# A change to a kernel

A Trainium2 kernel in raw Bass. Each change is traced through the code before it is run; then its result is given, and at the end why.

## The inputs

The reference program's inputs, by name, type and shape:

~~~text
x: float32 [64, 128, 512]
adj: float32 [128, 128]
L0_gnn_bias: float32 [128]
L1_gnn_bias: float32 [512]
L2_gnn_bias: float32 [512]
L3_gnn_W_lang: float32 [512, 512]
L3_gnn_W_grav: float32 [512, 512]
L3_gnn_W_V: float32 [512, 512]
L3_gnn_W_O: float32 [512, 512]
L3_gnn_gate_logit: float32 []
L3_gnn_log_sigma: float32 []
~~~

## The kernel

This version passes the check below. Parts that the changes do not touch are left out, as marked.

~~~python
import concourse.bass as bass
from concourse import mybir
from contextlib import ExitStack
F32 = mybir.dt.float32
F16 = mybir.dt.float16
ALU = mybir.AluOpType
ACT = mybir.ActivationFunctionType
AX = mybir.AxisListType
def gnn_kernel(nc, x, adj, bias0, bias1, bias2, w_lang, w_grav, w_v, w_o, gate_logit, log_sigma, out):
    NB, L, N = x.shape
    P = 128
    assert L == P
    T = N // P
    G = 4
    NG = NB // G
# ... lines 16 to 21 left out
    XN_SCALE = 2.0 ** 8
    ADJ_SCALE = 2.0 ** 10
    W1_SCALE = 2.0 ** 8
    XW_SCALE = 2.0 ** 6
# ... lines 26 to 30 left out
    with ctx:
        ctx.enter_context(nc.allow_non_contiguous_dma(reason="biases of one element per partition"))
        def sb(name, shape, dt):
            return ctx.enter_context(nc.sbuf_tensor(name, shape, dt))
        def sem(name):
            return ctx.enter_context(nc.semaphore(name))
        bank = [ctx.enter_context(nc.psum_tensor(f"bank{i}", [P, N], F32)) for i in range(8)]
        ident = sb("ident", [P, P], F32)
        ones = sb("ones", [P, P], F32)
# ... lines 40 to 42 left out
        adj_off = sb("adj_off", [P, P], F32)
        adj_s = sb("adj_s", [P, P], F32)
        adj_hi = sb("adj_hi", [P, P], F16)
        adj_lo = sb("adj_lo", [P, P], F16)
# ... lines 47 to 63 left out
        x_hi = sb("x_hi", [P, G, N], F16)
        x_lo = sb("x_lo", [P, G, N], F16)
        xw_hi = sb("xw_hi", [P, 2, N], F16)
        xw_lo = sb("xw_lo", [P, 2, N], F16)
        t_sb = sb("t_sb", [P, G, N], F32)
        y_f = sb("y_f", [P, G, N], F32)
        y_hi = sb("y_hi", [P, G, N], F16)
        y_lo = sb("y_lo", [P, G, N], F16)
        h_two = [sb("h_sb0", [P, G, N], F32), sb("h_sb1", [P, G, N], F32)]
# ... lines 73 to 83 left out
        expo = sb("expo", [P, N], F32)
        a_g = sb("a_g", [P, N], F32)
# ... lines 86 to 88 left out
        k_g = sb("k_g", [P, N], F32)
# ... lines 90 to 98 left out
        rstd = sb("rstd", [P, 5, G], F32)
        nmr = sb("nmr", [P, 4, G], F32)
# ... lines 101 to 105 left out
        coef = sb("coef", [P, 2, G], F32)
        xa = [x_in, xb]
        sqr = t_sb
        xn_f = y_f
        xn_hi, xn_lo = y_hi, y_lo
        ss = sb("ss", [P, G * T], F32)
        ssm = sb("ssm", [P, G * T], F32)
        rs = sb("rs", [P, 5, G * T], F32)
        s_sb = h_two[0]
        work = t3
        a_sb = o_sb
        w_stage = [y_f, t_sb, xb, x_in]
        wot = yt_hi[:, :, :, :].rearrange("p a t n -> p (a t n)").bitcast(F32).rearrange(
            "p (t n) -> p t n", t=T)
        prod_f = yt_lo[:, :, :, :].rearrange("p a t n -> p (a t n)").bitcast(F32).rearrange(
            "p (t n) -> p t n", t=T)
# ... lines 122 to 127 stand in the diff
        xa_in = [sem("xa_in0"), sem("xa_in1")]
        squared = sem("squared")
        x_turned = sem("x_turned")
        ss_done = sem("ss_done")
        rs_link = sem("rs_link")
        rs_sqrt = sem("rs_sqrt")
        rb_done = sem("rb_done")
        xn_done = sem("xn_done")
        xnhi_done = sem("xnhi_done")
        xnlo_done = sem("xnlo_done")
        sim_done = sem("sim_done")
        w_in = sem("w_in")
        s_copied = sem("s_copied")
        s_turned = sem("s_turned")
        s_mirrored = sem("s_mirrored")
# ... lines 143 to 165 left out
        xwhi_done = sem("xwhi_done")
        xwlo_done = sem("xwlo_done")
# ... lines 168 to 170 left out
        dve_link = sem("dve_link")
# ... lines 172 to 174 left out
        norm_ready = sem("norm_ready")
        yhi_done = sem("yhi_done")
        yf_done = sem("yf_done")
        ylo_done = sem("ylo_done")
        h_done = sem("h_done")
# ... lines 180 to 186 left out
        gram_done = sem("gram_done")
        sq_ready = sem("sq_ready")
        pe_bc = sem("pe_bc")
        dist_done = sem("dist_done")
        exp_done = sem("exp_done")
        ag_done = sem("ag_done")
        cg_ready = sem("cg_ready")
        cl_ready = sem("cl_ready")
        kg_done = sem("kg_done")
        k_done = sem("k_done")
        t3_done = sem("t3_done")
        st3_done = sem("st3_done")
        o_done = sem("o_done")
        out_sent = sem("out_sent")
        pool_link = sem("pool_link")
        RS_LINKS, DG_LINKS = 6, 9
# ... lines 203 to 209 stand in the diff
        GRAM_BANK = bank[6]
        BC_BANK = bank[7]
        MIX_N, WIDE_N, TR_N = 3 * G, 2 * T + 2 * G, T + 1
        mix_of = lambda layer, g, b: MIX_N * g + G * layer + b
        GRAV, LANG = 0, 1
        yt_of = lambda which, g, j: WIDE_N * g + T * which + j
        u_of = lambda g, b: WIDE_N * g + 2 * T + b
        ku_of = lambda g, b: WIDE_N * g + 2 * T + G + b
        def stages_before(i):
            if isinstance(i, int):
                return min(i, NG), max(i - 1, 0), max(i - 2, 0)
            return i, i - 1, i - 2
        def r_of(i, what):
            order = ["ln0", "ln3", "ln1", "lang", "ln2"]
            if isinstance(i, int):
                fronts, backs, tails = stages_before(i)
                here = {"ln0": i < NG, "ln1": i < NG, "ln2": i < NG, "lang": 1 <= i <= NG, "ln3": i >= 2}
                return 3 * fronts + backs + tails + [w for w in order if here[w]].index(what)
            return 5 * i - 3 + order.index(what)
        LINKS = (3 * 5, 17, 6)
        def links_before(i):
            if isinstance(i, int):
# ... lines 232 to 234 left out
        def bcast_mid(ap, n):
            return ap.rearrange("p (a m) -> p a m", a=1).to_broadcast([P, n, ap.shape[1]])
        def bcast_last(ap, m):
            return ap.rearrange("p (n a) -> p n a", a=1).to_broadcast([P, ap.shape[1], m])
        def tiles(ap):
            return ap.rearrange("p (t m) -> p t m", t=T)
        block = ctx.enter_context(nc.Block())
        @block.sync
        def _(eng):
# ... lines 244 to 254 left out
            with eng.Fori(1, NG // 2) as pair:
                for u in range(2):
                    eng.wait_ge(xn_done, (2 * pair + u - 1) * G)
                    eng.wait_ge(x_turned, (2 * pair + u - 1) * G)
                    load_xa(2 * pair + u, u)
# ... lines 260 to 281 left out
            with eng.Fori(2, NG - 1) as i:
                next_x(i + 1)
                store(i - 2)
            for g in range(NG - 3, NG):
                store(g)
            eng.wait_ge(out_sent, 16 * NG)
        @block.tensor
        def _(eng):
            def product3(dst, a_hi, a_lo, b_hi, b_lo, start, stop):
                eng.matmul(dst, a_hi, b_hi, start=start, stop=False)
                eng.matmul(dst, a_hi, b_lo, start=False, stop=False)
                return eng.matmul(dst, a_lo, b_hi, start=False, stop=stop)
            def turn_x(q, u, b, loads=0, first=False):
# ... lines 295 to 298 left out
                for t in range(T):
                    c = slice(t * P, (t + 1) * P)
                    last = eng.transpose(XT_BANK[b % 2][:, c], xa[u][:, b, c], ident[:, :])
                last.then_inc(x_turned, 1)
            def spread_norms(q, u, b, first=False):
# ... lines 304 to 307 left out
                for t in range(T):
                    c = b * T + t
                    last = eng.transpose(RB_BANK[b % 2][:, t * P:(t + 1) * P],
                                         rs[:, 3 + u, c:c + 1].to_broadcast([P, P]), ident[:, :])
                last.then_inc(rb_done, 1)
            def similarity(q, b, first=False, end=False):
                eng.wait_ge(xnlo_done, q * G + b + 1)
                eng.wait_ge(xnhi_done, q * G + b + 1)
                for t in range(T):
                    c = slice(t * P, (t + 1) * P)
                    r = slice(t * P, N)
                    last = product3(S_BANK[t][:, t * P:N], xn_hi[:, b, c], xn_lo[:, b, c],
                                    xn_hi[:, b, r], xn_lo[:, b, r], start=first, stop=end)
                last.then_inc(sim_done, 1)
# ... lines 322 to 339 left out
            with eng.Fori(0, NG // 2 - 1) as pair:
                sim_group(2 * pair + 1, 1, loads=pair + 2)
                sim_group(2 * pair + 2, 0, loads=pair + 2)
            sim_group(NG - 1, 1, end=True)
            for i in range(1, T):
                for j in range(i):
                    eng.wait_ge(s_copied, j + 1)
                    last = eng.transpose(bank[4 + i][:, j * P:(j + 1) * P], s_sb[:, j, i * P:(i + 1) * P], ident[:, :])
                last.then_inc(s_turned, 1)
            eng.wait_ge(w_in, 64)
            eng.wait_ge(s_copied, T)
            for f in range(T):
                if f >= 2:
                    eng.wait_ge(wot_done, f - 1)
                for e in range(T):
                    last = eng.transpose(bank[f % 2][:, e * P:(e + 1) * P],
                                         w_stage[3][:, f, e * P:(e + 1) * P], ident[:, :])
                last.then_inc(wot_turned, 1)
            eng.wait_ge(wot_done, T)
            k = 0
            for lhs, rhs in ((w_stage[1], w_stage[1]), (w_stage[0], w_stage[0]), (w_stage[2], wot)):
                for d in range(T):
                    if k >= 2:
                        eng.wait_ge(prod_hi, k - 1)
                    for e in range(T):
                        last = eng.matmul(bank[2 + k % 2][:, :], lhs[:, e, d * P:(d + 1) * P], rhs[:, e, :],
                                          start=(e == 0), stop=(e == T - 1))
                    last.then_inc(prod_done, 1)
                    k += 1
            eng.wait_ge(a_done, T)
            for t in range(T):
                for s in range(T):
                    last = eng.matmul(bank[4][:, t:t + 1], a_sb[:, s, t * P:(t + 1) * P], ones[:, 0:1],
                                      start=(s == 0), stop=(s == T - 1))
            last.then_inc(dg_done, 1)
            eng.wait_ge(dg_link, DG_LINKS)
            eng.wait_ge(s_mirrored, T - 1)
            for t in range(T):
                last = eng.transpose(bank[5][:, t * P:(t + 1) * P], dcol[:, 4, t:t + 1].to_broadcast([P, P]), ident[:, :])
            last.then_inc(db_done, 1)
            def xw(g, b, first=False):
# ... lines 381 to 391 stand in the diff
                if not first:
                    eng.wait_ge(mix_used, m - 1)
            def spread(g, b, first=False):
                n = G * g + b
                eng.wait_ge(xwlo_done, n + 1)
                mix_bank(mix_of(0, g, b), first)
                for t in range(T):
                    c = slice(t * P, (t + 1) * P)
                    last = product3(MIX_BANK[b % 2][:, :], xw_hi[:, b % 2, c], xw_lo[:, b % 2, c],
                                    an_hi[:, t, :], an_lo[:, t, :], start=(t == 0), stop=(t == T - 1))
                last.then_inc(pe_mix, 1)
            def mix(layer, g, b):
                eng.wait_ge(yhi_done, 2 * G * g + G * (layer - 1) + b + 1)
                eng.wait_ge(ylo_done, 2 * G * g + G * (layer - 1) + b + 1)
                mix_bank(mix_of(layer, g, b))
                product3(MIX_BANK[b % 2][:, :], w1_hi[:, :], w1_lo[:, :], y_hi[:, b, :], y_lo[:, b, :],
                         start=True, stop=True).then_inc(pe_mix, 1)
            def turn_h(g, par, j, first=False):
                if j == 0:
                    eng.wait_ge(h_done, G * (g + 1))
                if not first:
                    eng.wait_ge(tr_used, TR_N * g + j - (j > 0))
                for b in range(G):
                    last = eng.transpose(TR_BANK[j % 2][:, b * P:(b + 1) * P], h_two[par][:, b, j * P:(j + 1) * P],
                                         ident[:, :])
                last.then_inc(pe_tr, 1)
# ... lines 418 to 420 left out
            def yt(which, g, j, first=False):
# ... lines 422 to 426 left out
                for d in range(T):
                    last = product3(WIDE_BANK[j % 2][:, :], p_hi[:, d, c], p_lo[:, d, c], ht_hi[:, d, :], ht_lo[:, d, :],
                                    start=(d == 0), stop=(d == T - 1))
                last.then_inc(pe_wide, 1)
            def grams(which, g, first=False):
                eng.wait_ge(wide_used, yt_of(which, g, T - 1) + 1)
                if not first:
                    eng.wait_ge(gram_done, 2 * g + which)
                for b in range(G):
                    c = slice(b * P, (b + 1) * P)
                    for j in range(T):
                        last = product3(GRAM_BANK[:, c], yt_hi[:, which, j, c], yt_lo[:, which, j, c],
                                        ht_hi[:, j, c], ht_lo[:, j, c], start=(j == 0), stop=(j == T - 1))
                last.then_inc(pe_gram, 1)
            def u_product(g, b):
                wide_bank(u_of(g, b))
                c = slice(b * P, (b + 1) * P)
                for d in range(T):
                    last = product3(WIDE_BANK[b % 2][:, :], ht_hi[:, d, c], ht_lo[:, d, c], m_hi[:, d, :], m_lo[:, d, :],
                                    start=(d == 0), stop=(d == T - 1))
                last.then_inc(pe_wide, 1)
            def spread_column(which, g):
# ... lines 449 to 451 left out
                else:
                    eng.wait_ge(norm_ready, r_of(g + 1, "lang") + 1)
                    eng.wait_ge(dist_done, g + 1)
                for b in range(G):
                    col = (sq[:, 0, b:b + 1], rstd[:, 4, b:b + 1])[which]
                    last = eng.transpose(BC_BANK[:, b * P:(b + 1) * P], col.to_broadcast([P, P]), ident[:, :])
                last.then_inc(pe_bc, 1)
            def turn_k(g):
                eng.wait_ge(k_done, g + 1)
                for b in range(G):
                    c = slice(b * P, (b + 1) * P)
                    last = eng.transpose(TR_BANK[0][:, c], k_sb[:, c], ident[:, :])
                last.then_inc(pe_tr, 1)
            def ku(g, b):
                eng.wait_ge(tr_used, TR_N * (g + 1))
                wide_bank(ku_of(g, b))
                c = slice(b * P, (b + 1) * P)
                product3(WIDE_BANK[b % 2][:, :], kt_hi[:, c], kt_lo[:, c], u_hi[:, b, :], u_lo[:, b, :],
                         start=True, stop=True).then_inc(pe_wide, 1)
            def iteration(i, par, front=True, back=True, tail=True):
# ... lines 472 to 479 stand in the diff
                    if tail and b == 0:
                        turn_k(c)
                    if tail and b > 0:
                        ku(c, b - 1)
                    if back:
                        for j in TURNS[b]:
                            turn_h(g, 1 - par, j, first=first_back and j < 2)
                    if front and b + 2 < G:
                        xw(i, b + 2)
                if tail:
                    ku(c, G - 1)
                if back:
                    for j in range(T):
                        yt(GRAV, g, j, first=first_back and j < 2)
                if front:
                    mix(1, i, 0)
                    mix(1, i, 1)
                if back:
# ... lines 498 to 501 left out
                if back:
# ... lines 503 to 512 left out
                if back:
# ... lines 514 to 517 left out
                if back:
# ... lines 519 to 524 left out
            iteration(0, 0, back=False, tail=False)
            iteration(1, 1, tail=False)
            with eng.Fori(1, NG // 2) as pair:
                iteration(2 * pair, 0)
                iteration(2 * pair + 1, 1)
            iteration(NG, 0, front=False)
            iteration(NG + 1, 1, front=False, back=False)
        @block.scalar
        def _(eng):
# ... lines 534 to 541 left out
            def split_hi(q, b, first=False):
# ... lines 543 to 545 left out
                eng.activation(xn_hi[:, b, :], xn_f[:, b, :], ACT.Copy).then_inc(xnhi_done, 1)
# ... lines 547 to 559 left out
            with eng.Fori(1, NG - 1) as q:
                norm_group(q)
            norm_group(NG - 1, end=True)
            eng.wait_ge(sim_done, NB)
            for t in range(T):
                eng.activation(s_sb[:, t, t * P:N], S_BANK[t][:, t * P:N], ACT.Copy,
                               scale=1.0 / (XN_SCALE * XN_SCALE * NB)).then_inc(s_copied, 1)
            for i in range(1, T):
                eng.wait_ge(s_turned, i)
                eng.activation(s_sb[:, i, 0:i * P], bank[4 + i][:, 0:i * P], ACT.Copy).then_inc(s_mirrored, 1)
            for f in range(T):
                eng.wait_ge(wot_turned, f + 1)
                eng.activation(wot[:, :, f * P:(f + 1) * P], tiles(bank[f % 2][:, :]), ACT.Copy).then_inc(wot_done, 1)
            k = 0
            for dst, scale in ((pg_hi, P_SCALE), (pl_hi, P_SCALE), (m_hi, M_SCALE)):
                for d in range(T):
# ... lines 576 to 578 left out
                    eng.activation(prod_f[:, k % T, :], bank[2 + k % 2][:, :], ACT.Copy, scale=scale).then_inc(anhi_done, 1)
                    eng.activation(dst[:, d, :], bank[2 + k % 2][:, :], ACT.Copy, scale=scale).then_inc(prod_hi, 1)
                    k += 1
            eng.wait_ge(dg_link, 1)
            eng.activation(dcol[:, 1, :], dcol[:, 0, :], ACT.Sqrt).then_inc(dg_sqrt, 1)
            for t in range(T):
                eng.wait_ge(anf_done, t + 1)
                eng.activation(an_hi[:, t, :], an_f[:, t, :], ACT.Copy).then_inc(anhi_done, 1)
            eng.preload_act_table_set("natural_log_exp_and_others")
            eng.wait_ge(small_in, 96)
            eng.activation(gate[:, 2:3], gate[:, 0:1], ACT.Exp, scale=-1.0).then_inc(gate_exp, 1)
            eng.activation(gate[:, 3:4], gate[:, 1:2], ACT.Exp, scale=-2.0).then_inc(gate_exp, 1)
            def x_split(g, b, first=False):
                if b == 0:
                    eng.wait_ge(x3_in, 16 * (g + 1))
                if not first:
                    eng.wait_ge(pe_xw, G * (g - 1) + b + 1)
                eng.activation(x_hi[:, b, :], x_in[:, b, :], ACT.Copy).then_inc(xhi_done, 1)
            def xw_split(g, b, first=False):
# ... lines 598 to 604 stand in the diff
                eng.wait_ge(var_ready, k + 1)
                src = half_var[:, row, :] if row < 4 else sq_h[:, :]
                eng.activation(ln_v[:, row, :], src, ACT.Ln, scale=-2.0).then_inc(act_link, 1)
                eng.wait_ge(act_link, k + 1)
                eng.activation(r0[:, row, :], ln_v[:, row, :], ACT.Exp, scale=-0.5).then_inc(r0_ready, 1)
            def y_split(layer, i):
                eng.wait_ge(norm_ready, r_of(i, f"ln{layer}") + 1)
                for b in range(G):
                    eng.activation(y_hi[:, b, :], t_sb[:, b, :], ACT.Identity, bias=nmr[:, layer, b:b + 1],
                                   scale=rstd[:, layer, b:b + 1]).then_inc(yhi_done, 1)
            def turned_split(dst, k, j, scale):
                eng.wait_ge(pe_tr, k + 1)
                eng.activation(dst, TR_BANK[j % 2][:, :], ACT.Copy, scale=scale).then_inc(trhi_done, 1)
# ... lines 618 to 624 stand in the diff
                    xw_split(i, 0, first_front)
                    xw_split(i, 1, first_front)
                for b in range(G):
                    if tail and b == 0:
                        turned_split(kt_hi[:, :], TR_N * c + T, 0, K_SCALE)
                    if back:
                        for j in TURNS[b]:
# ... lines 632 to 637 stand in the diff
                    wide_split(yt_hi[:, GRAV, 0, :], yt_of(GRAV, g, 0), 0, 1.0 / P_SCALE)
                if front:
                    y_split(0, i)
                if back:
                    wide_split(yt_hi[:, GRAV, 1, :], yt_of(GRAV, g, 1), 1, 1.0 / P_SCALE)
                if tail:
                    root_of(i, "ln3")
                if back:
                    for j in range(2, T):
                        wide_split(yt_hi[:, GRAV, j, :], yt_of(GRAV, g, j), j, 1.0 / P_SCALE)
                if tail:
                    eng.wait_ge(norm_ready, r_of(i, "ln3") + 1)
                    if not (isinstance(i, int) and i == 2):
                        eng.wait_ge(out_sent, 16 * c)
                    for b in range(G):
                        eng.activation(o_sb[:, b, :], t3[:, b, :], ACT.Identity, bias=nmr[:, 3, b:b + 1],
                                       scale=rstd[:, 3, b:b + 1]).then_inc(o_done, 1)
                if front:
                    root_of(i, "ln1")
                if back:
                    eng.wait_ge(pe_gram, 2 * g + GRAV + 1)
                    eng.activation(gram[:, GRAV, :], GRAM_BANK[:, :], ACT.Copy, scale=-2.0).then_inc(gram_done, 1)
                    wide_split(yt_hi[:, LANG, 0, :], yt_of(LANG, g, 0), 0, 1.0 / P_SCALE)
                if front:
                    y_split(1, i)
                if back:
                    wide_split(yt_hi[:, LANG, 1, :], yt_of(LANG, g, 1), 1, 1.0 / P_SCALE)
                    wide_split(yt_hi[:, LANG, 2, :], yt_of(LANG, g, 2), 2, 1.0 / P_SCALE)
                    eng.wait_ge(dist_done, g + 1)
                    eng.activation(expo[:, :], dist[:, :], ACT.Exp, scale=gate[:, 5:6]).then_inc(exp_done, 1)
                    wide_split(yt_hi[:, LANG, 3, :], yt_of(LANG, g, 3), 3, 1.0 / P_SCALE)
                    wide_split(u_hi[:, 0, :], u_of(g, 0), 0, 1.0 / M_SCALE)
                    eng.wait_ge(pe_gram, 2 * g + LANG + 1)
                    eng.activation(gram[:, LANG, :], GRAM_BANK[:, :], ACT.Copy).then_inc(gram_done, 1)
                    root_of(i, "lang")
# ... lines 673 to 698 stand in the diff
                eng.wait_ge(squared, q * G + b + 1)
                if b == 0 and not (isinstance(q, int) and q == 0):
                    eng.wait_ge(rs_link, q * RS_LINKS)
                eng.tensor_reduce(ss[:, b * T:(b + 1) * T], tiles(sqr[:, b, :]), AX.X, ALU.add).then_inc(ss_done, 1)
            def norms(q, u, meanwhile=None):
                k = [0]
                def link(ins):
                    k[0] += 1
                    ins.then_inc(rs_link, 1)
                    if k[0] < RS_LINKS:
                        eng.wait_ge(rs_link, q * RS_LINKS + k[0])
                eng.wait_ge(ss_done, G * (q + 1))
                link(eng.tensor_scalar(ssm[:, :], ss[:, :], 1e-24, None, ALU.max))
                if meanwhile:
                    meanwhile()
# ... lines 714 to 717 left out
                link(eng.tensor_scalar(rs[:, 2, :], rs[:, 2, :], -0.5 * XN_SCALE, 1.5 * XN_SCALE, ALU.mult, ALU.add))
# ... lines 719 to 740 left out
            with eng.Fori(0, NG // 2 - 1) as pair:
                norm_group(2 * pair + 1, 1)
                norm_group(2 * pair + 2, 0)
            norm_group(NG - 1, 1, end=True)
# ... lines 745 to 758 left out
            with eng.Fori(1, TOP_ROUNDS) as r:
# ... lines 760 to 776 left out
            dg(eng.tensor_scalar(dcol[:, 0, :], bank[4][:, 0:T], 2.0 ** -110, None, ALU.max))
            dg(eng.tensor_scalar(dcol[:, 6, :], bank[4][:, 0:T], 0.0, None, ALU.is_gt))
# ... lines 779 to 782 left out
            dg(eng.tensor_scalar(dcol[:, 3, :], dcol[:, 3, :], -0.5, 1.5, ALU.mult, ALU.add))
# ... lines 784 to 789 left out
            for t in range(T):
                eng.scalar_tensor_tensor(out=an_f[:, t, :], in0=a_sb[:, t, :], scalar=dcol[:, 5, t:t + 1],
                                         in1=bank[5][:, :], op0=ALU.mult, op1=ALU.mult).then_inc(anf_done, 1)
# ... lines 793 to 795 left out
            eng.wait_ge(gate_exp, 2)
            eng.tensor_scalar(gate[:, 4:5], gate[:, 2:3], 1.0, None, ALU.add).then_inc(gate_done, 1)
            eng.tensor_scalar(gate[:, 5:6], gate[:, 3:4], -0.5, None, ALU.mult).then_inc(gate_done, 1)
            eng.wait_ge(gate_done, 2)
            eng.reciprocal(gate[:, 6:7], gate[:, 4:5]).then_inc(gate_done, 1)
            eng.wait_ge(gate_done, 3)
            eng.tensor_scalar(gate[:, 7:8], gate[:, 6:7], -1.0, 1.0, ALU.mult, ALU.add).then_inc(gate_done, 1)
            eng.wait_ge(gate_done, 4)
            def iteration(i, par, front=True, back=True, tail=True):
                g, c = i - 1, i - 2
                base = links_before(i)
                k = [0]
                def link(ins):
                    k[0] += 1
                    ins.then_inc(dve_link, 1)
# ... lines 811 to 826 stand in the diff
                def measure(layer, b):
                    eng.wait_ge(mix_used, mix_of(layer, i, b) + 1)
                    eng.bn_stats(stats[:, layer, b, :], t_sb[:, b, :]).then_inc(stat_done, 1)
                def two_sums(layer, b):
                    add_up(layer, b)
                    add_up(layer, b + 1)
                    measure(layer, b)
                    measure(layer, b + 1)
                def refine(row, what, source):
                    eng.wait_ge(r0_ready, r_of(i, what) + 1)
                    link(eng.tensor_tensor(r_t[:, row, :], r0[:, row, :], r0[:, row, :], ALU.mult))
                    link(eng.tensor_tensor(r_t[:, row, :], r_t[:, row, :], source, ALU.mult))
                    return eng.scalar_tensor_tensor(out=rstd[:, row, :], in0=r_t[:, row, :], scalar=1.5,
                                                    in1=r0[:, row, :], op0=ALU.add, op1=ALU.mult)
                def layer_norm(layer):
                    what = f"ln{layer}"
                    if layer < 3:
                        eng.wait_ge(stat_done, mix_of(layer, i, G - 1) + 1)
                    else:
                        eng.wait_ge(st3_done, G * c + G)
                    eng.memset(held[:, 1:2], 0.0)
                    for b in range(G):
                        ins = eng.bn_aggr(mv[:, layer, b, :], stats[:, layer, b, :])
                    link(ins)
                    eng.tensor_scalar(half_var[:, layer, :], mv[:, layer, :, 1], LN_EPS, -0.5, ALU.add, ALU.mult).then_inc(var_ready, 1)
                    link(refine(layer, what, half_var[:, layer, :]))
# ... lines 853 to 863 stand in the diff
                                             op0=ALU.mult, op1=ALU.subtract).then_inc(tr_used, 1)
                def wide_rest(dst, hi, k, j, scale):
                    eng.wait_ge(widehi_done, (WIDE_N - G) * g + k + 1)
                    eng.scalar_tensor_tensor(out=dst, in0=WIDE_BANK[j % 2][:, :], scalar=scale, in1=hi,
                                             op0=ALU.mult, op1=ALU.subtract).then_inc(wide_used, 1)
                def yt_rest(which, j):
                    wide_rest(yt_lo[:, which, j, :], yt_hi[:, which, j, :], T * which + j, j, 1.0 / P_SCALE)
                def u_rest(b):
                    wide_rest(u_lo[:, b, :], u_hi[:, b, :], 2 * T + b, b, 1.0 / M_SCALE)
                def squares(which):
                    eng.wait_ge(gram_done, 2 * g + which + 1)
                    link(eng.tensor_tensor(tiles(diag[:, :]), tiles(gram[:, which, :]), bcast_mid(ident[:, :], G), ALU.mult))
                    ins = eng.tensor_reduce(sq[:, which, :], tiles(diag[:, :]), AX.X, ALU.add)
                    if which == GRAV:
                        ins.then_inc(sq_ready, 1)
# ... lines 879 to 881 left out
                def last_sum(b):
                    w = ku_of(c, b)
                    eng.wait_ge(pe_wide, w + 1)
                    if not (isinstance(i, int) and i == 2):
                        eng.wait_ge(o_done, G * (c - 1) + b + 1)
                    eng.scalar_tensor_tensor(out=t3[:, b, :], in0=WIDE_BANK[b % 2][:, :], scalar=1.0 / K_SCALE,
                                             in1=h_two[par][:, b, :], op0=ALU.mult, op1=ALU.add).then_inc(wide_used, 1)
# ... lines 889 to 893 left out
                if tail:
                    eng.wait_ge(cl_ready, c + 1)
                    link(eng.tensor_tensor(tiles(k_l[:, :]), tiles(a_l[:, :]), bcast_last(coef[:, 1, :], P), ALU.mult))
                    eng.wait_ge(kg_done, c + 1)
                    eng.tensor_tensor(k_sb[:, :], k_l[:, :], k_g[:, :], ALU.add).then_inc(k_done, 1)
                for b in range(G):
                    if front:
                        add_up(0, b)
                        measure(0, b)
                    if tail and b == 0:
                        turned_rest(kt_lo[:, :], kt_hi[:, :], TR_N * c + T, 0, K_SCALE)
                    if tail and b > 0:
                        last_sum(b - 1)
                    if back:
                        for j in TURNS[b]:
                            turned_rest(ht_lo[:, j, :], ht_hi[:, j, :], TR_N * g + j, j, 1.0)
                    if front and b + 2 < G:
                        xw_rest(b + 2)
                if tail:
                    last_sum(G - 1)
                if front:
# ... lines 915 to 923 stand in the diff
                    layer_norm(3)
                if back:
                    yt_rest(GRAV, 2)
                    yt_rest(GRAV, 3)
                if front:
                    two_sums(1, 0)
                    two_sums(1, 2)
                    layer_norm(1)
# ... lines 932 to 940 stand in the diff
                    link(eng.scalar_tensor_tensor(out=diag[:, :], in0=BC_BANK[:, :], scalar=-0.5, in1=gram[:, GRAV, :],
                                                  op0=ALU.mult, op1=ALU.add))
                    link(eng.scalar_tensor_tensor(out=tiles(dist[:, :]), in0=bcast_last(sq[:, 0, :], P), scalar=-0.5,
                                                  in1=tiles(diag[:, :]), op0=ALU.mult, op1=ALU.add))
                    eng.tensor_scalar(dist[:, :], dist[:, :], 0.0, None, ALU.max).then_inc(dist_done, 1)
                    yt_rest(LANG, 2)
                    yt_rest(LANG, 3)
                    eng.wait_ge(ag_done, g + 1)
                    link(eng.tensor_reduce(deg[:, 0, :], tiles(a_g[:, :]), AX.X, ALU.add))
                    link(eng.tensor_scalar(deg_c[:, 0, :], deg[:, 0, :], NORM_EPS, None, ALU.max))
                    link(eng.reciprocal(inv_deg[:, 0, :], deg_c[:, 0, :]))
                    eng.tensor_scalar(coef[:, 0, :], inv_deg[:, 0, :], gate[:, 7:8], None, ALU.mult).then_inc(cg_ready, 1)
                    u_rest(0)
                    squares(LANG)
                    eng.tensor_scalar(sq_h[:, :], sq[:, 1, :], NORM_EPS * NORM_EPS, -0.5, ALU.max, ALU.mult).then_inc(var_ready, 1)
                    link(eng.scalar_tensor_tensor(out=tiles(a_l[:, :]), in0=tiles(gram[:, LANG, :]), scalar=0.0,
                                                  in1=bcast_mid(adj_off[:, :], G), op0=ALU.max, op1=ALU.mult))
                    link(refine(4, "lang", sq_h[:, :]))
                    eng.tensor_copy(r_t[:, 4, 0:1], rstd[:, 4, 0:1]).then_inc(norm_ready, 1)
                    if front:
                        two_sums(2, 0)
                    u_rest(1)
# ... lines 963 to 971 stand in the diff
                    link(eng.tensor_reduce(deg[:, 1, :], tiles(a_l[:, :]), AX.X, ALU.add))
                    link(eng.tensor_tensor(deg_r[:, :], deg[:, 1, :], rstd[:, 4, :], ALU.mult))
                    link(eng.tensor_scalar(deg_c[:, 1, :], deg_r[:, :], NORM_EPS, None, ALU.max))
                    link(eng.reciprocal(inv_deg[:, 1, :], deg_c[:, 1, :]))
                    eng.scalar_tensor_tensor(out=coef[:, 1, :], in0=inv_deg[:, 1, :], scalar=gate[:, 6:7],
                                             in1=rstd[:, 4, :], op0=ALU.mult, op1=ALU.mult).then_inc(cl_ready, 1)
                    u_rest(3)
                elif front:
# ... lines 980 to 988 stand in the diff
            iteration(1, 1, tail=False)
            iteration(2, 0)
            iteration(3, 1)
            with eng.Fori(2, NG // 2) as pair:
                iteration(2 * pair, 0)
                iteration(2 * pair + 1, 1)
            iteration(NG, 0, front=False)
            iteration(NG + 1, 1, front=False, back=False)
        @block.gpsimd
        def _(eng):
            eng.memset(zeros[:, :], 0.0).then_inc(const_set, 1)
            eng.memset(ones[:, :], 1.0).then_inc(const_set, 1)
            eng.wait_ge(const_set, 2)
            eng.affine_select(out=ident[:, :], in_=zeros[:, :], compare_op=ALU.not_equal, fill=1.0, base=0,
                              pattern=[[-1, P]], channel_multiplier=1).then_inc(const_set, 1)
            eng.affine_select(out=not_eye[:, :], in_=ones[:, :], compare_op=ALU.not_equal, fill=0.0, base=0,
# ... lines 1005 to 1009 left out
            with eng.Fori(0, NG) as q:
# ... lines 1011 to 1029 left out
            made(eng.tensor_tensor(adj_off[:, :], adj_sb[:, :], not_eye[:, :], ALU.mult))
            made(eng.tensor_scalar(adj_s[:, :], adj_sb[:, :], ADJ_SCALE, 0.0, ALU.mult, ALU.add))
            made(eng.tensor_copy(adj_hi[:, :], adj_s[:, :]))
            eng.tensor_tensor(adj_lo[:, :], adj_s[:, :], adj_hi[:, :], ALU.subtract).then_inc(adj_made, 1)
            made(eng.tensor_tensor(w1_f[:, :], adj_sb[:, :], adj_sb[:, :], ALU.mult))
            made(eng.tensor_tensor(w1_f[:, :], w1_f[:, :], ident[:, :], ALU.add))
            made(eng.tensor_scalar(w1_f[:, :], w1_f[:, :], W1_SCALE, 0.0, ALU.mult, ALU.add))
            made(eng.tensor_copy(w1_hi[:, :], w1_f[:, :]))
            eng.tensor_tensor(w1_lo[:, :], w1_f[:, :], w1_hi[:, :], ALU.subtract).then_inc(adj_made, 1)
            k2 = 0
            for hi, lo in ((pg_hi, pg_lo), (pl_hi, pl_lo), (m_hi, m_lo)):
                for d in range(T):
                    eng.wait_ge(prod_hi, k2 + 1)
                    eng.tensor_tensor(lo[:, d, :], prod_f[:, k2 % T, :], hi[:, d, :], ALU.subtract).then_inc(prod_lo, 1)
                    k2 += 1
            def x_rest(g, b, first=False):
                if not first:
                    eng.wait_ge(mix_used, mix_of(0, g - 1, b) + 1)
                eng.wait_ge(xhi_done, G * g + b + 1)
# ... lines 1049 to 1077 stand in the diff
_INS = ['x', 'adj', 'L0_gnn_bias', 'L1_gnn_bias', 'L2_gnn_bias', 'L3_gnn_W_lang', 'L3_gnn_W_grav', 'L3_gnn_W_V',
        'L3_gnn_W_O', 'L3_gnn_gate_logit', 'L3_gnn_log_sigma']
_OUT = (64, 128, 512)
def kernel(**inputs):
    import numpy as np
    import concourse.bacc as bacc
    from concourse.bass_utils import run_bass_kernel_spmd as run
    nc = bacc.Bacc("TRN2", target_bir_lowering=False, num_devices=1)
    arrays, args = {}, []
    for name in _INS:
        a = np.asarray(inputs[name])
        if a.ndim == 0:
            a = a.reshape(1, 1)
        a = np.ascontiguousarray(a)
        arrays[f"in_{name}"] = a
        args.append(nc.dram_tensor(f"in_{name}", a.shape, mybir.dt.from_np(a.dtype), kind="ExternalInput").ap())
# ... lines 1094 to 1097 left out
~~~

## The check

Each version is built for the chip and then run in the instruction-level simulator with its race detector on. The run must end, and the outputs must be finite and agree with the reference within bounds. A version can fail by a data race, a semaphore race, a deadlock, NaN or inf, wrong values, a read of memory that it has not written, or a refusal by the build. The simulator fills memory that was never written with NaN and refuses most reads of bytes that still belong to an earlier tile.

## Change 1, to the kernel above

~~~diff
--- before.py
+++ after.py
@@ -122,6 +122,7 @@
         an_f = prod_f
         top8 = sb("top8", [P, T, 8], F32)
         held = sb("held", [P, 2], F32)
+        pool_held = sb("pool_held", [P, 1], F32)
         dcol = sb("dcol", [P, 8, T], F32)
         const_set = sem("const_set")
         small_in = sem("small_in")
@@ -203,7 +204,7 @@
         S_BANK = bank[0:4]
         XT_BANK = [bank[4], bank[7]]
         RB_BANK = [bank[5], bank[6]]
-        XW_BANK = bank[0]
+        XW_BANK = [bank[0], bank[6]]
         MIX_BANK = [bank[1], bank[2]]
         WIDE_BANK = [bank[3], bank[4]]
         TR_BANK = [bank[5], bank[7]]
@@ -381,11 +382,13 @@
                 n = G * g + b
                 eng.wait_ge(xhi_done, n + 1)
                 eng.wait_ge(xlo_done, n + 1)
-                if not first:
-                    eng.wait_ge(xwlo_done, n)
+                if b >= 2:
+                    eng.wait_ge(xwlo_done, n - 1)
+                if b == 1 and not first:
+                    eng.wait_ge(gram_done, 2 * (g - 1))
                 for t in range(T):
                     c = slice(t * P, (t + 1) * P)
-                    last = product3(XW_BANK[:, c], x_hi[:, b, c], x_lo[:, b, c], adj_hi[:, :], adj_lo[:, :],
+                    last = product3(XW_BANK[b % 2][:, c], x_hi[:, b, c], x_lo[:, b, c], adj_hi[:, :], adj_lo[:, :],
                                     start=True, stop=True)
                 last.then_inc(pe_xw, 1)
             def mix_bank(m, first=False):
@@ -472,8 +475,8 @@
                 g, c = i - 1, i - 2
                 first_front, first_back = front and not back and not tail, back and not tail
                 if front:
-                    xw(i, 0, first=first_front)
-                    xw(i, 1)
+                    xw(i, 0)
+                    xw(i, 1, first=not tail)
                 for b in range(G):
                     if front:
                         spread(i, b, first=first_front and b < 2)
@@ -598,7 +601,7 @@
                 eng.wait_ge(pe_xw, G * g + b + 1)
                 if not first:
                     eng.wait_ge(pe_mix, mix_of(0, g, b - 2) + 1 if b >= 2 else mix_of(0, g - 1, b + 2) + 1)
-                eng.activation(xw_hi[:, b % 2, :], XW_BANK[:, :], ACT.Copy, scale=XW_SCALE / ADJ_SCALE).then_inc(xwhi_done, 1)
+                eng.activation(xw_hi[:, b % 2, :], XW_BANK[b % 2][:, :], ACT.Copy, scale=XW_SCALE / ADJ_SCALE).then_inc(xwhi_done, 1)
             def root_of(i, what):
                 row = {"ln0": 0, "ln1": 1, "ln2": 2, "ln3": 3, "lang": 4}[what]
                 k = r_of(i, what)
@@ -618,7 +621,10 @@
             def wide_split(dst, w, j, scale):
                 eng.wait_ge(pe_wide, w + 1)
                 eng.activation(dst, WIDE_BANK[j % 2][:, :], ACT.Copy, scale=scale).then_inc(widehi_done, 1)
-            def iteration(i, front=True, back=True, tail=True, prep=True):
+            def h_row(par, b):
+                eng.activation(h_two[par][:, b, :], t_sb[:, b, :], ACT.Identity, bias=nmr[:, 2, b:b + 1],
+                               scale=rstd[:, 2, b:b + 1]).then_inc(h_done, 1)
+            def iteration(i, par, front=True, back=True, tail=True, prep=True):
                 g, c = i - 1, i - 2
                 first_front = front and not back and not tail
                 if front:
@@ -632,6 +638,9 @@
                             turned_split(ht_hi[:, j, :], TR_N * g + j, j, 1.0)
                     if front and b + 2 < G:
                         xw_split(i, b + 2)
+                if front and prep:
+                    for b in range(G):
+                        x_split(i + 1, b)
                 if front:
                     root_of(i, "ln0")
                 if back:
@@ -673,26 +682,30 @@
                     wide_split(u_hi[:, 1, :], u_of(g, 1), 1, 1.0 / M_SCALE)
                 if front:
                     root_of(i, "ln2")
-                if front and prep:
-                    x_split(i + 1, 0)
-                    x_split(i + 1, 1)
                 if back:
                     wide_split(u_hi[:, 2, :], u_of(g, 2), 2, 1.0 / M_SCALE)
-                if front and prep:
-                    x_split(i + 1, 2)
-                    x_split(i + 1, 3)
+                if front:
+                    eng.wait_ge(norm_ready, r_of(i, "ln2") + 1)
+                    for b in range(2):
+                        h_row(par, b)
                 if back:
                     wide_split(u_hi[:, 3, :], u_of(g, 3), 3, 1.0 / M_SCALE)
+                if front:
+                    for b in range(2, G):
+                        h_row(par, b)
             for b in range(G):
                 x_split(0, b, first=True)
-            iteration(0, back=False, tail=False)
-            iteration(1, tail=False)
-            iteration(2)
-            with eng.Fori(3, NG - 1) as i:
-                iteration(i)
-            iteration(NG - 1, prep=False)
-            iteration(NG, front=False)
-            iteration(NG + 1, front=False, back=False)
+            iteration(0, 0, back=False, tail=False)
+            iteration(1, 1, tail=False)
+            iteration(2, 0)
+            iteration(3, 1)
+            with eng.Fori(2, NG // 2 - 1) as pair:
+                iteration(2 * pair, 0)
+                iteration(2 * pair + 1, 1)
+            iteration(NG - 2, 0)
+            iteration(NG - 1, 1, prep=False)
+            iteration(NG, 0, front=False)
+            iteration(NG + 1, 1, front=False, back=False)
         @block.vector
         def _(eng):
             def sum_squares(q, b):
@@ -811,16 +824,18 @@
                     eng.wait_ge(dve_link, base + k[0])
                 def xw_rest(b):
                     eng.wait_ge(xwhi_done, G * i + b + 1)
-                    eng.scalar_tensor_tensor(out=xw_lo[:, b % 2, :], in0=XW_BANK[:, :], scalar=XW_SCALE / ADJ_SCALE,
+                    eng.scalar_tensor_tensor(out=xw_lo[:, b % 2, :], in0=XW_BANK[b % 2][:, :], scalar=XW_SCALE / ADJ_SCALE,
                                              in1=xw_hi[:, b % 2, :], op0=ALU.mult, op1=ALU.subtract).then_inc(xwlo_done, 1)
                 def add_up(layer, b):
                     m = mix_of(layer, i, b)
                     eng.wait_ge(pe_mix, m + 1)
                     if layer == 0:
                         eng.wait_ge(xb_done, G * i + b + 1)
+                        if not (isinstance(i, int) and i == 0):
+                            eng.wait_ge(h_done, G * (i - 1) + b + 1)
                         scale, other = 1.0 / (XW_SCALE * AN_SCALE), xb[:, b, :]
                     else:
-                        eng.wait_ge(yhi_done, 2 * G * i + G * (layer - 1) + b + 1)
+                        eng.wait_ge(ylo_done, 2 * G * i + G * (layer - 1) + b + 1)
                         scale, other = 1.0 / W1_SCALE, (bias1_row, bias2_row)[layer - 1][:, :]
                     eng.scalar_tensor_tensor(out=t_sb[:, b, :], in0=MIX_BANK[b % 2][:, :], scalar=scale,
                                              in1=other, op0=ALU.mult, op1=ALU.add).then_inc(mix_used, 1)
@@ -853,11 +868,6 @@
                     link(eng.scalar_tensor_tensor(out=nmr[:, layer, :], in0=mv[:, layer, :, 0], scalar=-1.0,
                                                   in1=rstd[:, layer, :], op0=ALU.mult, op1=ALU.mult))
                     eng.tensor_copy(r_t[:, layer, 0:1], rstd[:, layer, 0:1]).then_inc(norm_ready, 1)
-                def y_full(layer, b):
-                    if not (isinstance(i, int) and i == 0 and layer == 0):
-                        eng.wait_ge(ylo_done, 2 * G * i + G * (layer - 1) + b + 1)
-                    eng.tensor_scalar(y_f[:, b, :], t_sb[:, b, :], rstd[:, layer, b:b + 1], nmr[:, layer, b:b + 1],
-                                      ALU.mult, ALU.add).then_inc(yf_done, 1)
                 def turned_rest(dst, hi, n, j, scale):
                     eng.wait_ge(trhi_done, n + 1)
                     eng.scalar_tensor_tensor(out=dst, in0=TR_BANK[j % 2][:, :], scalar=scale, in1=hi,
@@ -915,9 +925,6 @@
                     layer_norm(0)
                 if back:
                     yt_rest(GRAV, 0)
-                if front:
-                    for b in range(G):
-                        y_full(0, b)
                 if back:
                     yt_rest(GRAV, 1)
                 if tail:
@@ -932,9 +939,6 @@
                 if back:
                     squares(GRAV)
                     yt_rest(LANG, 0)
-                if front:
-                    for b in range(G):
-                        y_full(1, b)
                 if back:
                     yt_rest(LANG, 1)
                     eng.wait_ge(pe_bc, 2 * g + 1)
@@ -963,9 +967,6 @@
                     if front:
                         two_sums(2, 2)
                         layer_norm(2)
-                        for b in range(G):
-                            eng.tensor_scalar(h_two[par][:, b, :], t_sb[:, b, :], rstd[:, 2, b:b + 1],
-                                              nmr[:, 2, b:b + 1], ALU.mult, ALU.add).then_inc(h_done, 1)
                     u_rest(2)
                     eng.wait_ge(pe_bc, 2 * g + 2)
                     link(eng.tensor_tensor(a_l[:, :], BC_BANK[:, :], a_l[:, :], ALU.mult))
@@ -980,9 +981,6 @@
                     two_sums(2, 0)
                     two_sums(2, 2)
                     layer_norm(2)
-                    for b in range(G):
-                        eng.tensor_scalar(h_two[par][:, b, :], t_sb[:, b, :], rstd[:, 2, b:b + 1], nmr[:, 2, b:b + 1],
-                                          ALU.mult, ALU.add).then_inc(h_done, 1)
                 want = LINKS[0] * front + LINKS[1] * back + LINKS[2] * tail
                 assert k[0] == want, (k[0], want, front, back)
             iteration(0, 0, back=False, tail=False)
@@ -1049,29 +1047,34 @@
                 eng.tensor_tensor(x_lo[:, b, :], x_in[:, b, :], x_hi[:, b, :], ALU.subtract).then_inc(xlo_done, 1)
                 eng.tensor_scalar(xb[:, b, :], x_in[:, b, :], 1.0, bias0_col[:, :], ALU.mult, ALU.add).then_inc(xb_done, 1)
             def y_rest(layer, i):
+                eng.wait_ge(norm_ready, r_of(i, f"ln{layer}") + 1)
+                eng.tensor_tensor(pool_held[:, :], ones[:, 0:1], ones[:, 0:1], ALU.mult)
                 for b in range(G):
                     n = 2 * G * i + G * layer + b
+                    eng.tensor_scalar(y_f[:, b, :], t_sb[:, b, :], rstd[:, layer, b:b + 1], nmr[:, layer, b:b + 1],
+                                      ALU.mult, ALU.add).then_inc(yf_done, 1)
                     eng.wait_ge(yf_done, n + 1)
                     eng.wait_ge(yhi_done, n + 1)
                     eng.tensor_tensor(y_lo[:, b, :], y_f[:, b, :], y_hi[:, b, :], ALU.subtract).then_inc(ylo_done, 1)
             def iteration(i, front=True, back=True, prep=True):
                 g = i - 1
-                if front:
-                    y_rest(0, i)
-                    y_rest(1, i)
-                if back:
-                    eng.wait_ge(exp_done, g + 1)
-                    eng.tensor_tensor(tiles(a_g[:, :]), tiles(expo[:, :]), bcast_mid(adj_off[:, :], G), ALU.mult).then_inc(ag_done, 1)
-                if back:
-                    eng.wait_ge(cg_ready, g + 1)
-                    eng.tensor_tensor(tiles(k_g[:, :]), tiles(a_g[:, :]), bcast_last(coef[:, 0, :], P), ALU.mult).then_inc(kg_done, 1)
                 if front and prep:
                     for b in range(G):
                         x_rest(i + 1, b)
+                if front:
+                    y_rest(0, i)
+                    y_rest(1, i)
+                if back:
+                    eng.wait_ge(exp_done, g + 1)
+                    eng.tensor_tensor(tiles(a_g[:, :]), tiles(expo[:, :]), bcast_mid(adj_off[:, :], G), ALU.mult).then_inc(ag_done, 1)
+                if back:
+                    eng.wait_ge(cg_ready, g + 1)
+                    eng.tensor_tensor(tiles(k_g[:, :]), tiles(a_g[:, :]), bcast_last(coef[:, 0, :], P), ALU.mult).then_inc(kg_done, 1)
             for b in range(G):
                 x_rest(0, b, first=True)
             iteration(0, back=False)
-            with eng.Fori(1, NG - 1) as i:
+            iteration(1)
+            with eng.Fori(2, NG - 1) as i:
                 iteration(i)
             iteration(NG - 1, prep=False)
             iteration(NG, front=False)
~~~

### Trace

1. The diff, in order.
 - New SBUF tile `pool_held` [P,1] F32.
 - `XW_BANK` becomes `[bank[0], bank[6]]`; `GRAM_BANK` is also `bank[6]`.
 - `xw`: waits become `xwlo_done` ≥ n-1 for b ≥ 2, and `gram_done` ≥ 2(g-1) for b == 1 unless `first`. The caller passes `first=not tail` for b = 1.
 - Scalar: `xw_split` reads `XW_BANK[b % 2]`; new `h_row`; `iteration` takes `par`; all four `x_split(i+1)` move before `root_of(i,"ln0")`; the loop is unrolled by pairs.
 - Vector: `xw_rest` uses the new bank; `add_up` waits on `h_done` (layer 0) and on `ylo_done` in place of `yhi_done`; `y_full` and the `h_two` writes go.
 - Pool: `y_rest` computes `y_f` itself after a `norm_ready` wait and a dummy op; `x_rest(i+1)` moves to the front; iteration 1 is peeled.

2. Bank 0, even b. For `xw(i,0)`, n = 4i, no wait for the previous reader of bank 0, `xw_rest(2)` of i-1, which makes `xwlo_done` 4(i-1)+3. Is that covered? In iteration i-1 the PE ran `spread(i-1,3)`, waiting `xwlo_done` ≥ 4(i-1)+4. PE waits block its queue, so this passed earlier. The scalar read precedes, since `xw_rest` waits `xwhi_done`. For b = 2, n-1 = 4i+1: `xw_rest(0)` of i is done. For b = 3, n-1 = 4i+2: `xw_rest(1)` is done. Covered. For i = 0 bank 0 was last used by setup as `bank[f % 2]`, read by scalar `wot_done`; PE waited `wot_done` ≥ T. Covered.

3. Bank 6, odd b, against `GRAM_BANK`. `xw(i,1)` waits `gram_done` ≥ 2(i-1), with `gram_done` counting two per g. The last grams before iteration i are for g = i-2 (iteration i-1's back), so the count is 2(i-2)+2 = 2(i-1). This includes the LANG copy by scalar. Right. i = 2: `gram_done` ≥ 2, g = 0 done. For i = 1, `first=not tail` skips; no grams had run. The opposite direction: `grams(GRAV,g)` in iteration i writes bank 6 after `xw(i,3)`; were its readers `xw_split(3)` and `xw_rest(3)` done? `spread(i,3)` waits `xwlo_done` 4i+4, and sits earlier in the PE loop. With front false there is no xw. Covered.

4. Bank 6 at i = 0: `xw(0,1)` first. Setup used bank 6 as `bank[4+i]`, i = 2, read by the scalar mirror; the PE waits `s_mirrored` ≥ T-1 before the `db_done` transposes. `RB_BANK` use is earlier. In start flags, every group is start=True with three products to one column slice, closed before the next slice. Covered.

5. Gram wait and deadlock. `gram_done` for LANG of g = i-2 comes from scalar iteration i-1, before `h_row`. PE's `xw(i,1)` needs it at the start of iteration i. Scalar iteration i-1 at that point awaits PE work already issued, `pe_gram`, then u products, and Vector's steps of the same iteration. Scalar reaches `wide_split(u3)` needing `u_product(g,3)`, issued in PE iteration i-1. No cycle.

6. `x_split(i+1,b)` now sits after the spread loop in iteration i. It waits `x3_in` ≥ 16(i+2) and `pe_xw` ≥ 4i+b+1, which is all xw of i, issued before and inside the PE's b loop. It writes `x_hi`, whose Pool reader is `x_rest(i,b)`: `pe_xw` implies `xlo_done`, covering it. `x_in` is loaded by sync `next_x(i+1)`, whose lines are left out; it must wait for Pool's reads of group i (`xb_done`, `xlo_done`), finished at the front of Pool iteration i-1. Scalar's read of `x_in` is covered by `xhi_done`, which Pool waits on. Sync also runs `store(i-2)` after `next_x(i+1)`, so loading i+1 follows store(i-3), whose `o_done` comes from scalar iteration i-1. Iteration i's `x_split(i+1)` then needs nothing later. No cycle.

7. Pool `x_rest(i+1,b)` waits `mix_used` ≥ `mix_of(0,i,b)`+1 = 12i+b+1 and `xhi_done` 4(i+1)+b+1. `add_up(0,b)` of i is done by Vector in its b loop, and `add_up` is the reader of `xb`. `x_lo` readers: `pe_xw` through `xhi_done` after `x_split`. Vector's `add_up(0,b)` of i waits `xb_done` 4i+b+1, produced in Pool iteration i-1. Then Pool's `y_rest(0,i)` follows. Scalar's `x_split(i+1)` precedes `root_of(ln0)`, so no loop.

8. `h_two` written by scalar. `h_row(par,b)` waits `norm_ready` for ln2, reads `t_sb` and `nmr[2]`, and writes `h_two[par]`. Earlier readers of `h_two[par]`, group i-2: `turn_h` in PE iteration i-1, and `last_sum(c=i-2)` in Vector iteration i, `in1=h_two[par]`. Vector emitted those before `layer_norm(2)` of i, with `wide_used`, and scalar waits `norm_ready` from Vector. Does `norm_ready` imply completion of `last_sum`? Vector is strict FIFO; the `dve_link` waits in between do not name `wide_used`, but PE's `wide_bank` waits on later u products do. More directly, `mix_used`/`stat_done` of later instructions complete behind it on one in-order engine, and the passing code already relies on such a spare copy before `norm_ready`. The PE's `turn_h` reads of i-1 reach scalar through `pe_tr` waits in scalar's own `turned_split`. Covered.

9. `t_sb` under its new reader. `h_row` at i reads; `add_up(0,b)` at i+1 waits `h_done` ≥ 4i+b+1. `h_done` grows 4 per iteration, in order b = 0..3. Right. Other `t_sb` users: Pool's `y_f` and scalar's `y_split`. `add_up(1,b)` waits `ylo_done` ≥ 8i+b+1, which follows Pool's read, and Pool had waited `yhi_done` for the same n, so scalar's read is also past. `add_up(2,b)` waits 8i+4+b+1. Both covered. `bn_stats` reads are on Vector itself, which waits `stat_done` in `layer_norm` before the next layer's `add_up`.

10. `y_f` and `y_lo`, `y_hi`. Pool writes `y_f[b]` then reads it after `yf_done` n+1. WAR on `y_f` from the previous layer: same Pool partitions, and `ylo_done` is not waited on by Pool. Does anything order them? Pool's `norm_ready` wait for ln1 follows Vector's stat of layer 1, after `add_up(1,b)` with `ylo_done` for every b; across iterations, ln0 of i+1 follows `h_done`, which follows ln2, after `ylo_done` of layer 2. Covered. `y_lo`'s reader is PE `mix(layer+1)`, whose `pe_mix` Vector waits before those same norms. `y_hi` is unchanged. At i = 0, `y_f` was `w_stage[0]` and `xn_f`; PE's `prod_done` use ended before Vector reached norms, through `mix`. Covered. `yf_done` indices: 8i+4·layer+b, incremented in that order only by Pool. Right.

11. `norm_ready` count r_of. Order is ln0, ln3, ln1, lang, ln2. At steady i: ln0 → 5i-3, ln2 → 5i+1. Integer i = 2: 3·2+1+0 = 7 = 5·2-3; all five present. i = 1: 3+0+0 = 3; here ln0, ln1, lang, ln2, four items → 3..6. Formulas differ at i = 1 (5i-3 = 2), and Pool's peeled `iteration(1)` uses the integer form. With `Fori(2, NG-1)` the symbolic form holds. Scalar's `Fori(2, NG//2-1)` with NG = 16 covers 4..13, then 14 and 15 with `prep=False`, 16, 17: matches Vector.

12. Vector's `layer_norm(2)` waits: is scalar blocked before `h_row`? Scalar order at i: u1 split, `root_of(ln2)`, u2 split, then waits ln2, `h_row` 0,1, u3. Vector: `layer_norm(2)` before `u_rest(2)`; PE u2 needs `wide_used` of u0, u3 needs u1; `u_rest(1)` precedes. Vector then does `u_rest(2)`, BC, `u_rest(3)` needing the u3 split after `h_row`. `norm_ready` for ln2 needs only scalar's root. No cycle.

13. Does the Pool's dummy op and `norm_ready` semantics suffice for `rstd`/`nmr` visibility? The increment sits on a trailing `tensor_copy`, after `nmr`'s write was linked and waited. WAR on `rstd[layer]` and `nmr[layer]` at i+1: Vector's ln0 of i+1 rewrites after `stat_done`, after `add_up(1..2)` waits `ylo_done`. For ln2 at i+1, `h_done` was waited at i+1. For ln1 of i, `ylo_done` by `add_up(2)`. Covered. `pool_held` writes itself repeatedly on Pool: consecutive dummy ops on the same partitions, with `yf_done` waits and an ordered chain through `norm_ready` between them. `ones` was set at start, waited by `const_set`.

14. Legality: Pool ops touch SBUF only. Scalar `h_row` has SBUF pointer bias and scale, as `y_split` has. `tensor_scalar` on Pool with two [P,1] F32 scalars is as used with `bias0_col`. SBUF grows by 4 bytes of payload. Scalar code using `Identity` and `Copy` adds no table concern that the Trainium skill raises, cheap functions being in every set.

15. `h_done` consumer: `turn_h(g)` waits `h_done` ≥ 4(g+1) in PE iteration i = g+1. Scalar `h_row(par)` of i-1 is finished before. `last_sum` at c reads `h_two` on Vector: scalar wrote it two iterations ago, seen through `add_up` `h_done`; at i = NG and NG+1, no front, so no `add_up`. For c = 14 at i = 16, `h_done` of 14 was seen in iteration 15. For c = 15 at i = 17, Vector's `turned_rest` at i = 16 waits `trhi_done`, from `pe_tr`, behind PE's `h_done` ≥ 64. Transitively ordered.

16. Weighing. Every new reader and writer is ordered by a printed wait. The riskiest access is bank 6 shared by `xw(i,1)` and `GRAM_BANK`, closed by `eng.wait_ge(gram_done, 2 * (g - 1))` one way and `spread`'s `xwlo_done` wait the other. The residual risk is the unlinked `last_sum` read against `h_row`'s write, and the unseen `next_x`. The forecast is a pass.

Verdict before the run: it passes the check (chance of passing: 70 in 100).

### Result

The version passed the check.

## Why change 1 passed

A near version failed with a data race:

~~~text
RaceCondition: Single-core race (core 0)
WRITE(rstd) without proper synchronization with prior op READ(rstd) which is Pool instruction #163, but this WRITE is only synchronized with Pool instructions through #153.
Prior Instruction I-6457 :  PL TensorScalarPtr out=[dt.float32@y_f_set:[[2048, 128], [1, 512]]] in=[dt.float32@t_sb_set:[[2048, 128], [1, 512]], dt.float32@rstd_set:[[20, 128], [1, 1]], dt.float32@nmr_set:[[16, 128], [1, 1]]] op0=AluOpType.mult reverse0=False op1=AluOpType.add reverse1=False apply_transpose=False is_tensor_scalar_addr=False is_scalar_tensor_tensor=False is_tensor_tensor_scan=False negate_second_output=False  update:S[yf_done]++1
[cut]
~~~

From that version to this one:

~~~diff
--- before.py
+++ after.py
@@ -1074,5 +1074,6 @@
                 x_rest(0, b, first=True)
             iteration(0, back=False)
-            with eng.Fori(1, NG - 1) as i:
+            iteration(1)
+            with eng.Fori(2, NG - 1) as i:
                 iteration(i)
             iteration(NG - 1, prep=False)
~~~

The place most easily broken is Pool's new read of `rstd`, `nmr` and `t_sb` in `y_rest`, gated at b = 0 only by `eng.wait_ge(norm_ready, r_of(i, f"ln{layer}") + 1)`. `r_of` has two forms. For an integer i = 1 it gives `3 * fronts + backs + tails` = 3, and with `ln3` absent `ln0` sits at 3, `ln1` at 4, `lang` at 5 and `ln2` at 6. The loop form gives 5·1 - 3 = 2 for `ln0` and agrees on `ln1`, since it counts an `ln3` that iteration 1 lacks.

So `iteration(1)`, traced with an integer, waits for 4. The near version ran i = 1 inside `Fori(1, NG - 1)` and waited for 3, a count that `ln2` of iteration 0 already supplies. Its Pool `tensor_scalar` could then read `rstd` before Vector's `layer_norm(0)` of iteration 1 wrote it.

The message fits: a write of `rstd` unsynchronised with Pool #163, a `TensorScalarPtr` that reads `rstd` and updates `yf_done`. It prints no row or iteration, but the diff changes only the count for `ln0` at i = 1, so the read is of row 0 there. From i = 2 both forms give 5i - 3 (7 at i = 2), and the loop starts there. The rule comes from the code; the message confirms the pair of accesses.

On a chip. No chip run of this version is shown, and a pass in the simulator leaves that open.

The trace in hindsight. The forecast was right. Step 11 decided it: it recounted both forms of `r_of`, found 3 against 2 at i = 1, and named the peeled `iteration(1)`.

Step 10 is false in "after `ylo_done` of layer 2": `y_rest` runs only layers 0 and 1, and `add_up(2, b)` waits for layer 1's counts, 8i+4+b+1. The ordering it argued still holds.

Step 14 is false in "as used with `bias0_col`": that Pool `tensor_scalar` takes the immediate 1.0 and one [P,1] scalar. The printed precedents for two [P,1] scalars were on Vector, `y_full` and the `h_two` writes, which the change removes; the pass shows that the build takes this form on Pool.

Step 6 rests on left-out lines: "it must wait" is a guess about `next_x`. Step 8 leans on the left-out `wide_bank` and on the passing code. The pass settles both doubts, and the residual one in step 16 about `last_sum` against `h_row`, for the simulator only.

To carry over. When a new reader takes its wait count from a function with separate integer and loop-variable forms, evaluate both at the first trips and check that every loop starts where they agree.
